# A change to a kernel

A Trainium2 kernel in raw Bass. Each change is traced through the code before it is run; then its result is given, and at the end why.

## The inputs

From the reference program:

~~~python
kernel_name = 'mk_decoder_postln_d4_seqx_r8_0d83ea'
~~~

The reference program's inputs, by name, type and shape:

~~~text
x: float32 [32, 64, 256]
ctx_512: float32 [32, 64, 64]
L0_attn_wq: float32 [256, 256]
L0_attn_bq: float32 [256]
L0_attn_wk: float32 [256, 256]
L0_attn_bk: float32 [256]
L0_attn_wv: float32 [256, 256]
L0_attn_bv: float32 [256]
L0_attn_wg: float32 [256, 256]
L0_attn_bg: float32 [256]
L0_attn_wo: float32 [256, 256]
L0_attn_bo: float32 [256]
L0_attn_gn_w: float32 [256]
L0_attn_gn_b: float32 [256]
L0_attn_gamma: float32 [16]
L0_xattn_q_norm_w: float32 [256]
L0_xattn_k_norm_w: float32 [64]
L0_xattn_w_out: float32 [256, 256]
L0_ffn_router_w: float32 [64, 256]
L0_ffn_w1: float32 [64, 96, 256]
L0_ffn_v1: float32 [64, 96, 256]
L0_ffn_w2: float32 [64, 96, 256]
L1_attn_Wq: float32 [256, 256]
L1_attn_Wk: float32 [256, 256]
L1_attn_Wv: float32 [256, 256]
L1_attn_Wo: float32 [256, 256]
L1_attn_gate: float32 [1, 16, 1, 1]
L1_xattn_Wq: float32 [256, 256]
L1_xattn_Wkv_expand: float32 [512, 64]
L1_xattn_Wout: float32 [256, 256]
L1_ffn_weight: float32 [256, 256]
L1_ffn_bias: float32 [256]
L2_attn_in_proj_w: float32 [256, 8512]
L2_attn_conv_w: float32 [4352, 4]
L2_attn_conv_b: float32 [4352]
L2_attn_dt_bias: float32 [64]
L2_attn_A_log: float32 [64]
L2_attn_D_param: float32 [64]
L2_attn_norm_w: float32 [4096]
L2_attn_out_proj_w: float32 [4096, 256]
L2_xattn_Wq: float32 [2048, 256]
L2_xattn_w_kc_q: float32 [16, 128, 192]
L2_xattn_w_kc_kv: float32 [16, 128, 64]
L2_xattn_W_qr: float32 [16, 192, 64]
L2_xattn_W_kr: float32 [16, 64, 64]
L2_xattn_Wo: float32 [256, 2048]
L2_ffn_w_gate_up: float32 [2048, 256]
L2_ffn_w_down: float32 [256, 1024]
L3_attn_wq: float32 [256, 256]
L3_attn_bq: float32 [256]
L3_attn_wk: float32 [256, 256]
L3_attn_bk: float32 [256]
L3_attn_wv: float32 [256, 256]
L3_attn_bv: float32 [256]
L3_attn_wo: float32 [256, 256]
L3_attn_bo: float32 [256]
L3_ffn_Wg: float32 [256, 8]
L3_ffn_W1: float32 [8, 256, 352]
L3_ffn_W3: float32 [8, 256, 352]
L3_ffn_W2: float32 [8, 352, 256]
L3_ffn_sw1: float32 [256, 352]
L3_ffn_sw3: float32 [256, 352]
L3_ffn_sw2: float32 [352, 256]
~~~

## The kernel

This version passes the check below. Parts that the changes do not touch are left out, as marked.

~~~python
from contextlib import ExitStack
import numpy as np
import concourse.bass as bass
from concourse import mybir
LAYERS = (0, 1, 2, 3, 4, 5, 6, 7, 8, 9, 10, 11)
F32 = mybir.dt.float32
ALU = mybir.AluOpType
ACT = mybir.ActivationFunctionType
AX = mybir.AxisListType
B, S, D, DC = 32, 64, 256, 64
TOK = B * S
P = 128
NT = TOK // P
# ... lines 14 to 20 stand in the diff
    def s(self, name):
        assert name in self.base, name
        self.used.add(name)
        return self.sems[name]
    def after(self, name, n):
        return self.sems[name], self.base[name] + n
# ... lines 27 to 54 left out
        self.tensor, self.at = tensor, 0
    def take(self, dims, rows=P):
        n = int(np.prod(dims))
        assert self.at + n <= self.tensor.shape[1], (self.at, n, self.tensor.shape)
        ap = self.tensor[0:rows, self.at:self.at + n]
        self.at += n
        if len(dims) > 1:
            names = "abcdef"[:len(dims)]
            ap = ap.rearrange("p (" + " ".join(names) + ") -> p " + " ".join(names),
                              **{k: v for k, v in zip(names[1:], dims[1:])})
        return ap
# ... lines 66 to 71 left out
def attn_places(m, ar):
    m.xc, m.xT, m.r = ar.take([m.chains, D]), ar.take([m.chains, 2, P]), ar.take([m.chains, D])
    m.bn, m.stat = ar.take([m.chains, 6]), ar.take([m.chains, 16])
    m.qm, m.qT, m.kT = ar.take([m.chains, 2, 2, 4, S]), ar.take([m.chains, 2, P]), ar.take([m.chains, 2, P])
    m.pr, m.pT = ar.take([m.chains, 1024]), ar.take([m.chains, 1024])
    m.o, m.oT = ar.take([m.chains, D]), ar.take([m.chains, D])
    m.mx, m.sums, m.rinv = ar.take([m.chains, 16]), ar.take([m.chains, 16]), ar.take([m.chains, 16])
    m.cb = ar.take([m.chains, DC])
def full_places(m, ar, twice=2 * 2 * P):
    attn_places(m, ar)
    m.vd, place = ar.take([m.chains, 2, 8, 2, HD]), ar.take([m.chains, twice])
    if twice == 2 * DC:
        m.cb2 = place
    elif twice == 3 * P:
        m.ctxT = place[0:DC]
# ... lines 87 to 95 stand in the diff
    m.vd_ctx = m.vd
    m.qn, m.qk = ar.take([m.chains, D + DC]), ar.take([m.chains, 2 * D])
    m.qt1, m.qt2 = m.pr[:, :, 0:D + DC], m.pr[:, :, 512:512 + D + DC]
# ... lines 99 to 112 left out
def l10_places(m, ar):
    full_places(m, ar, 2 * DC)
    m.vd_ctx = m.vd.rearrange("p j b u e d -> p j (b u e d)").rearrange("p j (b u e d) -> p j b u e d", b=2, u=16, e=2)
    m.km8 = [m.qm.rearrange("p j a b c s -> p j a (b c) s"), ar.take([m.chains, 2, 8, S])]
# ... lines 117 to 122 stand in the diff
def dve_residual_norm(dve, m, L, i, y_name, y_of, scale_of=None):
# ... lines 124 to 129 stand in the diff
    for j in range(m.chains):
        T = i + j
        dve.wait_ge(*L.after("r_kept", T + 1))
# ... lines 133 to 135 left out
    for j in range(m.chains):
        dve.bn_aggr(m.stat[:, j, 0:2], m.bn[:, j, :]).then_inc(L.s("aggr_ready"), 1)
    for j in range(m.chains):
        T = i + j
# ... lines 140 to 142 left out
        T = i + j
# ... lines 144 to 152 left out
def act_xT(act, m, L, i):
    for j in range(m.chains):
        act.wait_ge(*L.after("xT_ready", i + j + 1))
        act.copy(m.xT[:, j], m.work(j)[:, 0:D].rearrange("p (h t) -> p h t", h=2)).then_inc(L.s("xT_kept"), 1)
def pe_projT(pe, m, out, w, j, dup=None):
    for h in range(2):
        for k in range(2):
            ins = pe.matmul(out[:, h * P:(h + 1) * P], w[:, k, h * P:(h + 1) * P], m.xT[:, j, k, :],
                            start=(k == 0), stop=(k == 1))
    return ins
def act_xT_twice(act, m, L, i):
    for j in range(m.chains):
        act.wait_ge(*L.after("xT_ready", i + j + 1))
        act.copy(m.xT[:, j], m.work(j)[:, 0:D].rearrange("p (h t) -> p h t", h=2))
        act.copy(m.xTd[:, j].rearrange("p h b (e s) -> p (h b) e s", e=2),
                 m.work(j)[:, 0:D].rearrange("p (a s) -> p a s", s=S).unsqueeze(2).to_broadcast([P, 4, 2, S]))\
           .then_inc(L.s("xT_kept"), 1)
def pe_v_twice(pe, m, j, w, bias=None):
    for b in range(2):
        out = m.work(j)[:, b * D:(b + 1) * D]
        for k in range(2):
            ins = pe.matmul(out, m.xTd[:, j, k, b, :], w[:, k, :], start=(k == 0), stop=(k == 1 and bias is None))
        if bias is not None:
            ins = pe.matmul(out, m.ones_row[0:1, :], bias, start=False, stop=True)
    return ins
def act_v_blocks(act, m, L, i):
    for j in range(m.chains):
        act.wait_ge(*L.after("v_ready", i + j + 1))
        for h2 in range(2):
            rows = slice(64 * h2, 64 * h2 + 64)
            ins = act.copy(m.vd[rows, j, :, :, h2, :],
                           m.work(j)[rows, :].rearrange("p (b u e d) -> p b u e d", b=2, u=8, e=2)[:, :, :, h2, :])
        ins.then_inc(L.s("v_kept"), 1)
def act_context_blocks(act, m, L, i, loaded):
    for j in range(m.chains):
        act.wait_ge(*loaded(i, j))
        for h2 in range(2):
            rows = slice(64 * h2, 64 * h2 + 64)
            for b in range(2):
                dst = m.vd_ctx[rows, j, b].rearrange("p (v c) e d -> p v c e d", c=2)[:, :, :, h2, :]
# ... lines 193 to 196 left out
def pe_scores_full(pe, m, L, i):
    for j in range(m.chains):
        T = i + j
        pe.wait_ge(*L.after("qm_ready", T + 1))
        pe.wait_ge(*L.after("kT_kept", T + 1))
        pe.wait_ge(*L.after("v_kept", T + 1))
        pe_pause(pe, m, j, 1)
        pe_products(pe, m, j, 0, m.qT[:, j].rearrange("p h t -> p (h t)"), m.qm).then_inc(L.s("scores_ready"), 1)
# ... lines 205 to 208 left out
        rows = slice(64 * g, 64 * g + 64)
# ... lines 210 to 215 left out
def pe_pv_full(pe, m, L, i):
    for j in range(m.chains):
        T = i + j
        pe.wait_ge(*L.after("pT_kept0", T + 1))
        pe.wait_ge(*L.after("pT_kept1", T + 1))
        pe.wait_ge(*L.after("v_kept", T + 1))
        for u in range(8):
            for b in range(2):
                ins = pe.matmul(m.work(j)[64 * b:64 * b + 64, u * 32:(u + 1) * 32], m.pT[:, j, u * P + 64 * b:u * P + 64 * b + 64],
                                m.vd[:, j, b, u].rearrange("p e d -> p (e d)"), start=True, stop=True)
        ins.then_inc(L.s("o_ready"), 1)
def dve_o_full(dve, m, L, i, scaled=True):
    for j in range(m.chains):
        T = i + j
        dve.wait_ge(*L.after("o_ready", T + 1))
        if scaled:
            dve.wait_ge(*L.after("rinv_ready", T + 1))
            ins = dve.tensor_tensor(m.o[:, j, :].rearrange("p (h d) -> p h d", d=HD),
                                    m.work(j)[:, 0:D].rearrange("p (h d) -> p h d", d=HD),
                                    m.rinv[:, j, :].unsqueeze(2).to_broadcast([P, H, HD]), ALU.mult)
        else:
            ins = dve.tensor_copy(m.o[:, j, :], m.work(j)[:, 0:D])
        ins.then_inc(L.s("o_kept"), 1)
def pe_out_full(pe, m, L, i, wo, bias=None):
    for j in range(m.chains):
        pe.wait_ge(*L.after("oT_kept", i + j + 1))
        for half in range(2):
            ins = pe.matmul(m.work(j)[:, 0:D], m.oT[:, j, half * P:(half + 1) * P], wo[:, half, :],
                            start=(half == 0), stop=(half == 1 and bias is None))
        if bias is not None:
            ins = pe.matmul(m.work(j)[:, 0:D], m.ones_row[0:1, :], bias, start=False, stop=True)
        ins.then_inc(L.s("y_ready"), 1)
def pe_proj(pe, m, out, w, j, bias=None):
    for k in range(2):
        ins = pe.matmul(out, m.xT[:, j, k, :], w[:, k, :], start=(k == 0), stop=(k == 1 and bias is None))
    if bias is not None:
        ins = pe.matmul(out, m.ones_row[0:1, :], bias, start=False, stop=True)
    return ins
# ... lines 254 to 264 left out
def dve_qmask(dve, m, L, j, src, mask, qm=None, name="qm_ready", heads=4):
    qm = m.qm if qm is None else qm
    for half in range(2):
        ins = dve.tensor_tensor(qm[:, j, half],
                                src[:, half * P:(half + 1) * P].rearrange("p (b s) -> p b s", b=2).unsqueeze(2)
                                .to_broadcast([P, 2, heads, S]),
                                mask[:, 0:heads].unsqueeze(1).unsqueeze(3).to_broadcast([P, 2, heads, S]), ALU.mult)
    ins.then_inc(L.s(name), 1)
def pe_scores(pe, m, L, i):
    for j in range(m.chains):
        T = i + j
        pe.wait_ge(*L.after("qm_ready", T + 1))
        pe.wait_ge(*L.after("kT_kept", T + 1))
        pe.wait_ge(*L.after("v_kept", T + 1))
        pe_scores_of(pe, m, j, m.qm, m.kT).then_inc(L.s("scores_ready"), 1)
def pe_pT(pe, m, L, i, name="exp_ready"):
# ... lines 281 to 293 left out
def pe_pv(pe, m, L, i, width, v_of):
    for j in range(m.chains):
        T = i + j
        pe.wait_ge(*L.after("pT_kept0", T + 1))
        pe.wait_ge(*L.after("pT_kept1", T + 1))
        pe.wait_ge(*L.after("v_kept", T + 1))
        for b in range(2):
            for u in range(8):
                rows = slice(64 * b, 64 * b + 64)
                ins = pe.matmul(m.obank(j, b)[:, u * width:(u + 1) * width], m.pT[rows, j, u * P:(u + 1) * P],
                                v_of(rows, j, u), start=True, stop=True)
        ins.then_inc(L.s("o_ready"), 1)
def v_mha(m):
    return lambda rows, j, u: m.v[rows, j, u * 32:(u + 1) * 32]
def dve_o(dve, m, L, i, shared, scaled=True):
    for j in range(m.chains):
        T = i + j
# ... lines 311 to 330 left out
def pe_oT(pe, m, L, i, name="o_kept"):
# ... lines 332 to 340 left out
def pe_out(pe, m, L, i, wo, bias=None):
    for j in range(m.chains):
        pe.wait_ge(*L.after("oT_kept", i + j + 1))
        for b in range(2):
            out = m.work(j)[b * 64:(b + 1) * 64, 0:D]
            for h2 in range(2):
                ins = pe.matmul(out, m.oT[:, j, b * P + h2 * 64:b * P + h2 * 64 + 64], wo[:, h2, :],
                                start=(h2 == 0), stop=(h2 == 1 and bias is None))
            if bias is not None:
                ins = pe.matmul(out, m.ones_row[0:1, 0:64], bias, start=False, stop=True)
        ins.then_inc(L.s("y_ready"), 1)
def dve_softmax(dve, m, L, i, causal):
    for j in range(m.chains):
        T = i + j
        dve.wait_ge(*L.after("scores_ready", T + 1))
        for g in range(2):
            sc = m.bank(j, g)[:, :].rearrange("p (f r k) -> p f r k", f=2, r=4)
            pr = m.pr[:, j, :].rearrange("p (f g r k) -> p f g r k", f=2, g=2, r=4)[:, :, g]
# ... lines 359 to 369 left out
    for j in range(m.chains):
        T = i + j
        dve.wait_ge(*L.after("max_ready", T + 1))
        if causal:
            pr = m.pr[:, j, :].rearrange("p (r k) -> p r k", k=S)
            ins = dve.tensor_tensor(pr, pr, m.mx[:, j, :].unsqueeze(2).to_broadcast([P, 16, S]), ALU.subtract)
        else:
            for g in range(2):
                sc = m.bank(j, g)[:, :].rearrange("p (f r k) -> p f r k", f=2, r=4)
                pr = m.pr[:, j, :].rearrange("p (f g r k) -> p f g r k", f=2, g=2, r=4)[:, :, g]
# ... lines 380 to 385 left out
        ins = act.activation(m.pr[:, j, :], m.pr[:, j, :], ACT.Exp)
        ins.then_inc(L.s("exp_ready"), 1)
def dve_sums(dve, m, L, i):
# ... lines 389 to 392 left out
    for j in range(m.chains):
        dve.wait_ge(*L.after("sum_ready", i + j + 1))
# ... lines 395 to 403 stand in the diff
    w = m.w
    with pe.Fori(0, NT // m.chains) as r:
        i = m.chains * r
        pe_xT(pe, m, L, i)
        for j in range(m.chains):
# ... lines 409 to 421 stand in the diff
        for j in range(m.chains):
# ... lines 423 to 453 stand in the diff
            act.wait_ge(*L.after("g_kept", i + j + 1))
            act.activation(m.gE[:, j], m.gT[:, j], ACT.Tanh, scale=0.5).then_inc(L.s("g_exp"), 1)
# ... lines 456 to 489 stand in the diff
            dve.tensor_reduce(m.s1[:, j, :], o3, AX.X, ALU.add).then_inc(L.s("s1_ready"), 1)
# ... lines 491 to 495 left out
        for j in range(m.chains):
            dve.wait_ge(*L.after("centred", i + j + 1))
            dve.tensor_tensor(m.o2[:, j, :], m.o[:, j, :], m.o[:, j, :], ALU.mult).then_inc(L.s("sq_ready"), 1)
        for j in range(m.chains):
            dve.wait_ge(*L.after("sq_ready", i + j + 1))
            dve.tensor_reduce(m.s1[:, j, :], m.o2[:, j, :].rearrange("p (r d) -> p r d", d=HD), AX.X, ALU.add)\
               .then_inc(L.s("s2_ready"), 1)
        for j in range(m.chains):
            dve.wait_ge(*L.after("gvar_ready", i + j + 1))
            dve.tensor_scalar(m.sums[:, j, :], m.bank(j, 0)[:, 32:48], LN_EPS, None, ALU.add).then_inc(L.s("gvar_kept"), 1)
        for j in range(m.chains):
            dve.wait_ge(*L.after("grstd_ready", i + j + 1))
            o3 = m.o[:, j, :].rearrange("p (r d) -> p r d", d=HD)
            dve.tensor_tensor(o3, o3, m.rinv[:, j, :].unsqueeze(2).to_broadcast([P, 16, HD]), ALU.mult)\
# ... lines 510 to 536 stand in the diff
        for j in range(m.chains):
# ... lines 538 to 548 left out
def l1_sync(sp, m, L):
    with sp.Fori(0, NT // m.chains) as r:
# ... lines 551 to 557 stand in the diff
    pe.wait_ge(m.s_w[1], 16 * m.n_w[1])
    with pe.Fori(0, NT // m.chains) as r:
# ... lines 560 to 569 left out
        pe_out_full(pe, m, L, i, m.w["l1_wo"])
def l1_act(act, m, L):
# ... lines 572 to 583 stand in the diff
            act.copy(m.qT[:, j], m.proj(j)[:, 0:D].rearrange("p (h t) -> p h t", h=2)).then_inc(L.s("kT_kept"), 1)
# ... lines 585 to 587 left out
def l1_dve(dve, m, L):
    w = m.w
    dve.memset(m.vd, 0.0).then_inc(L.s("v_zeroed"), 1)
    dve.wait_ge(m.s_w[1], 16 * m.n_w[1])
    with dve.Fori(0, NT // m.chains) as r:
# ... lines 593 to 620 left out
        for j in range(m.chains):
            dve.wait_ge(*L.after("kT_kept", i + j + 1))
# ... lines 623 to 626 left out
        dve_o_full(dve, m, L, i)
        dve_residual_norm(dve, m, L, i, "y_ready", lambda j: m.work(j)[:, 0:D])
# ... lines 629 to 636 stand in the diff
        for j in range(m.chains):
# ... lines 638 to 667 left out
def l3_act(act, m, L):
    act.wait_ge(m.s_w[3], 16 * m.n_w[3])
    act.activation(m.gsig[:, :], m.w["l3_gate"][:, :], ACT.Exp, scale=-1.0).then_inc(L.s("gate_exp"), 1)
# ... lines 671 to 676 stand in the diff
            act.wait_ge(*L.after("neg_ready", i + j + 1))
# ... lines 678 to 681 left out
def l3_dve(dve, m, L):
    w = m.w
    dve.memset(m.vd, 0.0).then_inc(L.s("v_zeroed"), 1)
# ... lines 685 to 692 left out
    with dve.Fori(0, NT // m.chains) as r:
        i = m.chains * r
        for j in range(m.chains):
            dve.wait_ge(*L.after("q_ready", i + j + 1))
            src = m.proj(j)[:, :].rearrange("p (x h b s) -> p x h b s", x=2, h=2, b=2)
            dve.tensor_tensor(m.rt1[:, j, :].rearrange("p (a s) -> p a s", s=S), m.proj(j)[:, :].rearrange("p (a s) -> p a s", s=S),
                              w["l3_cos"][:, :].unsqueeze(1).to_broadcast([P, 8, S]), ALU.mult)
            dst = m.rt2[:, j, :].rearrange("p (x h b s) -> p x h b s", x=2, h=2, b=2)
# ... lines 701 to 741 left out
        for j in range(m.chains):
            dve.wait_ge(*L.after("coef_ready", i + j + 1))
            pr = m.pr[:, j, :].rearrange("p (r k) -> p r k", k=S)
# ... lines 745 to 751 left out
        for j in range(m.chains):
            dve.wait_ge(*L.after("lin_part", i + j + 1))
            dve.wait_ge(*L.after("soft_part", i + j + 1))
            dve.tensor_tensor(m.pr[:, j, :], m.pr[:, j, :], m.pr2[:, j, :], ALU.add).then_inc(L.s("p_ready"), 1)
        dve_pT(dve, m, L, i)
        dve_o_full(dve, m, L, i, scaled=False)
        dve_residual_norm(dve, m, L, i, "y_ready", lambda j: m.work(j)[:, 0:D])
def plain_pool(pool, m, L):
# ... lines 760 to 767 stand in the diff
    n.update({"ctx_loaded%d" % j: 16 * NT // 4 for j in range(4)})
    n["v_zeroed"] = 1
    return n
def l4_sync(sp, m, L):
    with sp.Fori(0, NT // m.chains) as r:
# ... lines 773 to 779 stand in the diff
    pe.wait_ge(m.s_w[4], 16 * m.n_w[4])
    with pe.Fori(0, NT // m.chains) as r:
        i = m.chains * r
        pe_xT(pe, m, L, i)
        for j in range(m.chains):
# ... lines 785 to 795 left out
            ins.then_inc(L.s("v_ready"), 1)
# ... lines 797 to 800 left out
        pe_out_full(pe, m, L, i, w["l4_wo"])
def l4_act(act, m, L):
# ... lines 803 to 808 stand in the diff
            act.copy(m.qT[:, j], m.proj(j)[:, 0:D].rearrange("p (h t) -> p h t", h=2)).then_inc(L.s("kT_kept"), 1)
        act_v_blocks(act, m, L, i)
# ... lines 811 to 813 left out
def l4_dve(dve, m, L):
    dve.memset(m.vd, 0.0).then_inc(L.s("v_zeroed"), 1)
# ... lines 816 to 830 left out
def l5_pe(pe, m, L):
# ... lines 832 to 838 left out
    with pe.Fori(0, NT // m.chains) as r:
        i = m.chains * r
        pe_xT(pe, m, L, i)
        for j in range(m.chains):
            pe.wait_ge(*L.after("xT_kept", i + j + 1))
            pe_proj(pe, m, m.proj(j)[:, 0:D], m.ternT, j, m.w["l5_b"][0:1, :]).then_inc(L.s("y_ready"), 1)
def l5_act(act, m, L):
    act.wait_ge(*L.after("ternT_ready", 1))
# ... lines 847 to 852 stand in the diff
# ... lines 853 to 886 left out
def l9_pe(pe, m, L):
    w = m.w
    pe.wait_ge(m.s_w[9], 16 * m.n_w[9])
    with pe.Fori(0, NT // m.chains) as r:
# ... lines 891 to 898 left out
        for j in range(m.chains):
            pe.wait_ge(*L.after("krope_parts", i + j + 1))
            pe_v_twice(pe, m, j, w["l9_wv"], w["l9_bv"][0:1, :]).then_inc(L.s("v_ready"), 1)
# ... lines 902 to 905 left out
        pe_out_full(pe, m, L, i, w["l9_wo"], w["l9_bo"][0:1, :])
def l9_act(act, m, L):
# ... lines 908 to 913 stand in the diff
        act_pT(act, m, L, i)
        act_oT(act, m, L, i)
def l9_dve(dve, m, L):
    w = m.w
    dve.memset(m.vd, 0.0).then_inc(L.s("v_zeroed"), 1)
# ... lines 919 to 921 left out
        for name, ready, bias, bank, t in (("rope_parts", "q_ready", "l9_bq", lambda j: m.proj(j), m.rt1),
                                           ("krope_parts", "k_ready", "l9_bk", lambda j: m.bank(j, 0), m.rt2)):
# ... lines 924 to 961 left out
    m.xc, m.r, m.bn, m.stat = ar.take([2, D]), ar.take([2, D]), ar.take([2, 6]), ar.take([2, 16])
# ... lines 963 to 999 left out
        ins = pe.matmul(out, w["l2_first_half"][:, :], m.sel[:, 8 * c:8 * c + 8, :], start=False, stop=True)
    ins.then_inc(L.s("places_ready"), 1)
    for T in range(NT):
# ... lines 1003 to 1066 left out
    for T in range(NT):
        ins = dve.max(m.top[:, T, :], m.lg[:, T, :])
    then(ins)
    for T in range(NT):
        ins = dve.match_replace(out=m.tmp[:, T, :], in_to_replace=m.top[:, T, :], in_values=m.lg[:, T, :], imm_value=-3e38)
# ... lines 1072 to 1092 left out
        ins = dve.scalar_tensor_tensor(m.tmp[:, 8 * c:8 * c + 8, :].rearrange("p t e -> p (t e)"), m.flat(3 + c), 1.0,
                                       m.sel[:, 8 * c:8 * c + 8, :].rearrange("p t e -> p (t e)"), ALU.add, ALU.mult)
    then(ins)
    then(dve.tensor_scalar(m.posm[:, :, :], m.tmp[:, :, :], -1.0, None, ALU.add))
    for T in range(NT):
# ... lines 1098 to 1152 left out
CHUNKS = ((0, 128), (128, 128), (256, 96))
# ... lines 1154 to 1167 left out
    m.r, m.bn, m.stat = ar.take([2, D]), ar.take([2, 6]), ar.take([2, 16])
# ... lines 1169 to 1174 left out
        ar.take([NT]) for _ in range(11))
# ... lines 1176 to 1206 left out
    at, rows = CHUNKS[c]
# ... lines 1208 to 1290 left out
    rows = CHUNKS[c][1]
# ... lines 1292 to 1367 left out
    for T in range(NT):
        pool.indirect_dma_start(x_rows, bass.IndirectOffsetOnAxis(ap=m.idx_put[:, T:T + 1].bitcast(u32), axis=0),
                                m.x[:, T, :], None).then_inc(L.s("scattered"), 16)
# ... lines 1371 to 1378 left out
    for T in range(NT):
# ... lines 1380 to 1389 left out
def l6_names():
# ... lines 1391 to 1395 left out
    n.update({k: GROUPS * CT for k in ("x_ready6", "g_ready6", "x2T_ready", "diff_ready", "yT_ready", "out_added",
                                       "conv0", "x_tanh", "g_tanh", "decay_kept", "hid_sq", "conv1", "conv2", "conv3",
                                       "x2_kept", "g2_kept", "xdt_kept", "hid2_kept", "hid4_kept", "spread", "weighted",
# ... lines 1399 to 1414 stand in the diff
def channel_steps(eng, body):
# ... lines 1416 to 1441 left out
def l6_pe(pe, m, L):
    w = m.w
    X, G, XT, DF, OUT = m.flat(0), m.flat(1), m.flat(2), m.flat(3), 6
    pe.wait_ge(m.s_w[6], 16 * m.n_w[6])
    with pe.Fori(0, GROUPS) as g:
# ... lines 1447 to 1453 left out
        for side, bank in enumerate((X, G)):
# ... lines 1455 to 1463 left out
        def step(s, q, u, on):
# ... lines 1465 to 1490 left out
            if on(2):
                v = (u - 2) % 4
                pe.wait_ge(*L.after("xdt_kept", n - 1))
# ... lines 1494 to 1507 stand in the diff
                c0 = isinstance(s, int) and s == 3
# ... lines 1509 to 1520 left out
def l6_act(act, m, L):
    X, G, DF = m.flat(0), m.flat(1), m.flat(3)
# ... lines 1523 to 1530 left out
        act.activation(m.dta, m.dta, ACT.Ln, bias=1.0).then_inc(L.s("dt_ln"), 1)
        act.wait_ge(*L.after("bc_ready", g + 1))
        for side, bank in enumerate((X, G)):
# ... lines 1534 to 1537 left out
        act.activation(m.bct, m.bcy, ACT.Tanh, scale=0.5).then_inc(L.s("bc_tanh"), 1)
# ... lines 1539 to 1570 left out
def l6_dve(dve, m, L):
# ... lines 1572 to 1577 stand in the diff
        dve.wait_ge(*L.after("dt_ready", g + 1))
# ... lines 1579 to 1587 left out
        l6_conv(dve, m, L, "bc_conv", g, [w["l6_cbc"][:, a, :] for a in range(2)], [m.bcy[:, a, :] for a in range(2)], [X, G])
# ... lines 1589 to 1596 stand in the diff
# ... lines 1597 to 1612 left out
            if on(2):
                v = (u - 2) % 4
# ... lines 1615 to 1624 stand in the diff
        channel_steps(dve, step)
# ... lines 1626 to 1628 left out
        for t in range(4):
            dve.scalar_tensor_tensor(m.r4[:, t, :], m.flat(6 + t // 2)[:, (t % 2) * D:(t % 2 + 1) * D], m.rv[:, t:t + 1],
                                     m.xs[:, t, :], ALU.mult, ALU.add).then_inc(L.s("r_kept"), 1)
        dve_norm4_tail(dve, m, L, g)
def l6_pool(pool, m, L):
    w = m.w
    pool.wait_ge(m.s_w[6], 16 * m.n_w[6])
    with pool.Fori(0, GROUPS) as g:
        pool.wait_ge(*L.after("dA_kept", g + 1))
        pool.wait_ge(*L.after("cb_kept", g + 1))
        def step(s, q, u, on):
# ... lines 1640 to 1646 left out
            if on(1):
                v = (u - 1) % 4
# ... lines 1649 to 1657 stand in the diff
                pool.wait_ge(*L.after("out_loaded%d" % v, (qq + 1 + 8 * g) * 16))
                if not (isinstance(s, int) and s < 4):
                    pool.wait_ge(*L.after("out_added", n - 3))
                pool.tensor_tensor(m.wos[:, v % 2, :], w["l6_out"][:, v, 0:D], w["l6_out"][:, v, D + 1:D + 2].to_broadcast([P, D]),
                                   ALU.mult).then_inc(L.s("wo_scaled"), 1)
# ... lines 1663 to 1688 left out
    ar.at = start
# ... lines 1690 to 1692 left out
    m.r, m.bn, m.stat = ar.take([2, D]), ar.take([2, 6]), ar.take([2, 16])
# ... lines 1694 to 1696 left out
    ar.at = start
    m.pr, m.pT, m.oc = ar.take([2, 1024]), ar.take([2, 1024]), ar.take([2, 8, P])
# ... lines 1699 to 1913 left out
                dve.tensor_tensor(m.r[:, j, :], m.bank(j, 2)[:, 0:D], m.xs[:, 2 * u + j, :], ALU.add).then_inc(L.s("r_kept"), 1)
# ... lines 1915 to 1933 left out
        ins = act.copy(m.xsT[:, h, :], banks[h])
# ... lines 1935 to 1937 left out
        dve.tensor_tensor(m.r4[:, q, :], y_of(q), m.xs[:, q, :], ALU.add).then_inc(L.s("r_kept"), 1)
# ... lines 1939 to 2020 left out
def l10_sync(sp, m, L):
    with sp.Fori(0, NT // m.chains) as r:
# ... lines 2023 to 2029 stand in the diff
    pe.wait_ge(m.s_w[10], 16 * m.n_w[10])
    with pe.Fori(0, NT // m.chains) as r:
        i = m.chains * r
        pe_xT(pe, m, L, i)
        for f in range(ROUNDS):
# ... lines 2035 to 2054 left out
            for j in range(m.chains):
# ... lines 2056 to 2058 left out
                pe.wait_ge(*L.after("v_kept", i + j + 1))
# ... lines 2060 to 2065 left out
def l10_act(act, m, L):
# ... lines 2067 to 2072 stand in the diff
            for j in range(m.chains):
                n = ROUNDS * i + m.chains * f + j
                act.wait_ge(*L.after("shift_ready", n + 1))
                act.activation(m.pr[:, j, :], m.pr[:, j, :], ACT.Exp).then_inc(L.s("exp_ready"), 1)
            for j in range(m.chains):
                n = ROUNDS * i + m.chains * f + j
                act.wait_ge(*L.after("pT_ready", n + 1))
                act.copy(m.pT[:, j, 0:512], m.bank(j, 0)).then_inc(L.s("pT_kept0"), 1)
def l10_dve(dve, m, L):
# ... lines 2082 to 2084 left out
    with dve.Fori(0, NT // m.chains) as r:
# ... lines 2086 to 2093 left out
        for f in range(ROUNDS):
# ... lines 2095 to 2118 left out
            for j in range(m.chains):
                n = ROUNDS * i + m.chains * f + j
                dve.wait_ge(*L.after("pT_ready", n + 1))
                dve.tensor_copy(m.pT[:, j, 512:1024], m.bank(j, 1)).then_inc(L.s("pT_kept1"), 1)
            for j in range(m.chains):
# ... lines 2124 to 2126 left out
                dve.tensor_tensor(m.o[:, j, f * P:(f + 1) * P].rearrange("p (h d) -> p h d", d=8),
                                  m.work(j)[:, 0:P].rearrange("p (h d) -> p h d", d=8),
                                  m.rinv[:, j, :].unsqueeze(2).to_broadcast([P, 16, 8]), ALU.mult)\
# ... lines 2130 to 2135 stand in the diff
    0: (l0_names, l0_places, {"tensor": l0_pe, "scalar": l0_act, "vector": l0_dve, "gpsimd": l0_pool}),
# ... lines 2137 to 2154 left out
def build(nc, dram, out, scratch):
    with ExitStack() as ctx:
        def sb(name, shape, dt=F32):
            return ctx.enter_context(nc.sbuf_tensor(name, shape, dt))
        x_sb, ident, mhalf, ones_row, pause = (sb("x", [P, NT, D]), sb("ident", [P, P]), sb("mhalf", [P, 16]),
                                               sb("ones_row", [1, P]), sb("pause", [P, 1]))
        work_sb = sb("work", [P, WORK_WORDS])
# ... lines 2162 to 2167 left out
        first, *stages = stage_semaphores(nc, ctx, [{"x_written": 16}] + [LAYER_PARTS[n][0]() for n in LAYERS])
        plan = []
        n_loaded = [0, 0]
        for at, layer in enumerate(LAYERS):
# ... lines 2172 to 2179 left out
            else:
                m.chains = 2
                m.bank = lambda j, n: psum[:, 4 * j + n]
                m.work = lambda j: psum[:, 4 * j + 2]
                m.proj = lambda j: psum[:, 4 * j + 3]
# ... lines 2185 to 2190 stand in the diff
            m.ctx_tiles, m.ctxT_d = Tiles(dram["ctx"]), dram["ctxT"]
# ... lines 2192 to 2253 left out
        for parts, L, m in plan:
# ... lines 2255 to 2262 left out
    return (np.arange(length, dtype=np.float32)[:, None] * inv[None, :]).astype(np.float32)
# ... lines 2264 to 2309 left out
def layout(a):
    def kn(w):
        return w.reshape(-1, P, w.shape[1]).transpose(1, 0, 2)
    def cols(v):
        return v.reshape(-1, P).T
    def h2_major(w):
        return w.reshape(8, 2, HD, w.shape[1]).transpose(0, 2, 1, 3).reshape(P, 2, w.shape[1])
    def h2_cols(w):
        return w.reshape(w.shape[0], 8, 2, HD).transpose(0, 2, 1, 3).reshape(w.shape[0], D)
# ... lines 2319 to 2322 left out
    def all_rows(v):
        return np.broadcast_to(v.reshape(1, -1), (P, v.size))
    t = a["ctx_512"].reshape(NT, 2, S, DC).transpose(3, 0, 1, 2)
    ctxT = np.concatenate([np.stack([t, t], 3).reshape(DC, NT, 2 * P), t.reshape(DC, NT, P)], 2).reshape(DC, NT * 3 * P)
# ... lines 2327 to 2338 stand in the diff
    o["l3_wo"] = kn(a["L1_attn_Wo"].T)
    o["l3_gate"] = all_rows(a["L1_attn_gate"])
# ... lines 2341 to 2395 left out
~~~

## The check

Each version is built for the chip and then run in the instruction-level simulator with its race detector on. The run must end, and the outputs must be finite and agree with the reference within bounds. A version can fail by a data race, a semaphore race, a deadlock, NaN or inf, wrong values, a read of memory that it has not written, or a refusal by the build. The simulator fills memory that was never written with NaN and refuses most reads of bytes that still belong to an earlier tile.

## Change 1, to the kernel above

~~~diff
--- before.py
+++ after.py
@@ -14,7 +14,7 @@
 H, HD = 16, 16
 LN_EPS = 1e-5
 NEG = -1e30
-FOUR_CHAINS = (1, 4, 9, 10)
+FOUR_CHAINS = (0, 1, 4, 9, 10)
 class Layer:
     def __init__(self, sems, base):
         self.sems, self.base, self.used = sems, base, set()
@@ -87,9 +87,9 @@
     else:
         m.xTd = place.rearrange("p j (h b t) -> p j h b t", h=2, b=2)
 def l0_places(m, ar):
-    attn_places(m, ar)
-    m.v, m.o2 = ar.take([m.chains, D]), ar.take([m.chains, D])
-    m.s1, m.lng, m.decay = ar.take([m.chains, 16]), ar.take([8]), ar.take([8 * S])
+    full_places(m, ar)
+    m.o2 = m.r
+    m.s1, m.lng, m.decay = ar.take([m.chains, 16]), ar.take([H]), ar.take([H * S])
     m.gT, m.gE = ar.take([m.chains, 2, P]), ar.take([m.chains, 2, P])
 def l1_places(m, ar):
     full_places(m, ar, 2 * DC)
@@ -117,6 +117,10 @@
 def pool_copy_x(pool, m, L, T, j):
     pool.wait_ge(*L.after("x_written", T + 1 - m.chains))
     pool.tensor_copy(m.xc[:, j, :], m.x[:, T, :]).then_inc(L.s("x_copied"), 1)
+def act_copy_x(act, m, L, i):
+    for j in range(m.chains):
+        act.wait_ge(*L.after(m.chain_free, i + j + 1 - m.chains))
+        act.copy(m.xc[:, j, :], m.x[:, bass.ds(i + j, 1), :].rearrange("p a d -> p (a d)")).then_inc(L.s("x_copied"), 1)
 def pool_rstd(pool, m, L, T, j):
     pool.wait_ge(*L.after("var_ready", T + 1))
     pool.tensor_tensor(m.stat[:, j, 3:4], m.stat[:, j, 2:3], m.mhalf[:, 0:1], ALU.pow).then_inc(L.s("rstd_ready"), 1)
@@ -124,6 +128,7 @@
     for j in range(m.chains):
         T = i + j
         dve.wait_ge(*L.after(y_name, T + 1))
+        dve.wait_ge(*L.after("x_written", T + 1 - m.chains))
         dve.tensor_tensor(m.r[:, j, :], y_of(j), m.xc[:, j, :], ALU.add).then_inc(L.s("r_kept"), 1)
     dve_norm_tail(dve, m, L, i)
 def dve_norm_tail(dve, m, L, i):
@@ -395,9 +400,9 @@
         dve.reciprocal(m.rinv[:, j, :], m.sums[:, j, :]).then_inc(L.s("rinv_ready"), 1)
 def l0_names():
     n = per_tile(*CORE, "xT_ready", "xT_kept", "q_ready", "v_ready", "p_ready", "s1_ready", "mean_ready", "centred",
-                 "sq_ready", "s2_ready", "gvar_ready", "gvar_kept", "grstd_ready", "normed", "g_kept",
+                 "sq_ready", "s2_ready", "gvar_ready", "gvar_kept", "grstd_ready", "normed", "g_ready", "g_kept",
                  "g_exp", "gate_ready", "affine_ready")
-    n.update({"lng_ready": 1, "dist_ready": 8, "decay_exp": 1, "decay_ready": 1, "qT_part": 2 * NT})
+    n.update({"lng_ready": 1, "v_zeroed": 1, "dist_ready": H, "decay_exp": 1, "decay_ready": 1})
     return n
 def l0_pe(pe, m, L):
     pe.wait_ge(m.s_w[0], 16 * m.n_w[0])
@@ -409,13 +414,15 @@
             pe.wait_ge(*L.after("xT_kept", i + j + 1))
             pe_projT(pe, m, m.proj(j)[:, 0:D], w["l0_wq"], j)
             pe_projT(pe, m, m.proj(j)[:, D:2 * D], w["l0_wk"], j).then_inc(L.s("q_ready"), 1)
-            pe_proj(pe, m, m.work(j)[:, 0:D], w["l0_wv"], j, w["l0_bv"][0:1, :])
-            pe_projT(pe, m, m.work(j)[:, D:2 * D], w["l0_wg"], j).then_inc(L.s("v_ready"), 1)
+            pe_v_twice(pe, m, j, w["l0_wv"], w["l0_bv"][0:1, :]).then_inc(L.s("v_ready"), 1)
+        for j in range(m.chains):
+            pe.wait_ge(*L.after("kT_kept", i + j + 1))
+            pe_projT(pe, m, m.proj(j)[:, 0:D], w["l0_wg"], j).then_inc(L.s("g_ready"), 1)
         for j in range(m.chains):
             pe.wait_ge(*L.after("g_kept", i + j + 1))
-        pe_scores(pe, m, L, i)
+        pe_scores_full(pe, m, L, i)
         pe_pT(pe, m, L, i, "p_ready")
-        pe_pv(pe, m, L, i, 32, v_mha(m))
+        pe_pv_full(pe, m, L, i)
         for j in range(m.chains):
             pe.wait_ge(*L.after("s1_ready", i + j + 1))
             pe.matmul(m.bank(j, 0)[:, 0:16], m.blk[:, :], m.s1[:, j, :], start=True, stop=True).then_inc(L.s("mean_ready"), 1)
@@ -423,31 +430,32 @@
             pe.wait_ge(*L.after("s2_ready", i + j + 1))
             pe.matmul(m.bank(j, 0)[:, 32:48], m.blk[:, :], m.s1[:, j, :], start=True, stop=True).then_inc(L.s("gvar_ready"), 1)
         pe_oT(pe, m, L, i, "normed")
-        pe_out(pe, m, L, i, w["l0_wo"], w["l0_bo"][0:1, :])
+        pe_out_full(pe, m, L, i, w["l0_wo"], w["l0_bo"][0:1, :])
 def l0_act(act, m, L):
     w = m.w
     act.wait_ge(m.s_w[0], 16 * m.n_w[0])
+    act.wait_ge(*L.after("v_zeroed", 1))
     act.activation(m.lng[:, :], m.gam[:, :], ACT.Ln).then_inc(L.s("lng_ready"), 1)
-    act.wait_ge(*L.after("dist_ready", 8))
+    act.wait_ge(*L.after("dist_ready", H))
     act.activation(m.decay[:, :], m.decay[:, :], ACT.Exp).then_inc(L.s("decay_exp"), 1)
     with act.Fori(0, NT // m.chains) as r:
         i = m.chains * r
-        act_xT(act, m, L, i)
+        act_copy_x(act, m, L, i)
+        act_xT_twice(act, m, L, i)
         for j in range(m.chains):
             act.wait_ge(*L.after("q_ready", i + j + 1))
             for h in range(2):
                 act.activation(m.qT[:, j, h, :], m.proj(j)[:, h * P:(h + 1) * P], ACT.Identity,
-                               bias=m.w["l0_bq"][:, h:h + 1]).then_inc(L.s("qT_part"), 1)
+                               bias=m.w["l0_bq"][:, h:h + 1])
             for h in range(2):
                 ins = act.activation(m.kT[:, j, h, :], m.proj(j)[:, D + h * P:D + (h + 1) * P], ACT.Identity,
                                      bias=m.w["l0_bk"][:, h:h + 1])
             ins.then_inc(L.s("kT_kept"), 1)
-        for j in range(m.chains):
-            act.wait_ge(*L.after("v_ready", i + j + 1))
-            act.copy(m.v[:, j, :], m.work(j)[:, 0:D]).then_inc(L.s("v_kept"), 1)
-        for j in range(m.chains):
+        act_v_blocks(act, m, L, i)
+        for j in range(m.chains):
+            act.wait_ge(*L.after("g_ready", i + j + 1))
             for h in range(2):
-                ins = act.activation(m.gT[:, j, h, :], m.work(j)[:, D + h * P:D + (h + 1) * P], ACT.Identity,
+                ins = act.activation(m.gT[:, j, h, :], m.proj(j)[:, h * P:(h + 1) * P], ACT.Identity,
                                      bias=m.w["l0_bg"][:, h:h + 1])
             ins.then_inc(L.s("g_kept"), 1)
         for j in range(m.chains):
@@ -456,34 +464,31 @@
         act_pT(act, m, L, i)
 def l0_dve(dve, m, L):
     w = m.w
+    dve.memset(m.vd, 0.0).then_inc(L.s("v_zeroed"), 1)
     dve.wait_ge(*L.after("lng_ready", 1))
-    for u in range(8):
+    for u in range(H):
         dve.tensor_scalar(m.decay[:, u * S:(u + 1) * S], m.dist[:, :], m.lng[:, u:u + 1], None, ALU.mult)\
            .then_inc(L.s("dist_ready"), 1)
     dve.wait_ge(*L.after("decay_exp", 1))
     dec = m.decay[:, :].rearrange("p (u k) -> p u k", k=S)
-    dve.tensor_tensor(dec, dec, m.tril[:, :].unsqueeze(1).to_broadcast([P, 8, S]), ALU.mult).then_inc(L.s("decay_ready"), 1)
+    dve.tensor_tensor(dec, dec, m.tril[:, :].unsqueeze(1).to_broadcast([P, H, S]), ALU.mult).then_inc(L.s("decay_ready"), 1)
     dve.wait_ge(*L.after("decay_ready", 1))
     with dve.Fori(0, NT // m.chains) as r:
         i = m.chains * r
         for j in range(m.chains):
-            dve.wait_ge(*L.after("qT_part", (i + j + 1) * 2))
-            dve_qmask(dve, m, L, j, m.qT[:, j].rearrange("p h t -> p (h t)"), m.w["hmask_one"])
+            dve.wait_ge(*L.after("kT_kept", i + j + 1))
+            dve_qmask(dve, m, L, j, m.kT[:, j].rearrange("p h t -> p (h t)"), m.w["hmask_one"])
         for j in range(m.chains):
             dve.wait_ge(*L.after("scores_ready", i + j + 1))
             for g in range(2):
-                for f in range(2):
-                    sc = m.bank(j, g)[:, f * 256:(f + 1) * 256].rearrange("p (a b k) -> p a b k", a=2, b=2)
-                    u = f * 4 + g * 2
-                    pr = m.pr[:, j, u * P:(u + 2) * P].rearrange("p (a b k) -> p a b k", a=2, b=2)
-                    dm = m.decay[:, u * S:(u + 2) * S].rearrange("p (a k) -> p a k", a=2).unsqueeze(2).to_broadcast([P, 2, 2, S])
-                    ins = dve.tensor_tensor(pr, sc, dm, ALU.mult)
+                pr, dec = (t.rearrange("p (f g r k) -> p f g r k", f=2, g=2, r=4)[:, :, g] for t in (m.pr[:, j, :], m.decay))
+                ins = dve.tensor_tensor(pr, m.bank(j, g).rearrange("p (f r k) -> p f r k", f=2, r=4), dec, ALU.mult)
             ins.then_inc(L.s("p_ready"), 1)
         for j in range(m.chains):
             dve.wait_ge(*L.after("g_exp", i + j + 1))
             dve.scalar_tensor_tensor(m.gE[:, j], m.gE[:, j], 1.0, m.gT[:, j], ALU.add, ALU.mult).then_inc(L.s("gate_ready"), 1)
         dve_pT(dve, m, L, i)
-        dve_o(dve, m, L, i, False, scaled=False)
+        dve_o_full(dve, m, L, i, scaled=False)
         for j in range(m.chains):
             dve.wait_ge(*L.after("o_kept", i + j + 1))
             o3 = m.o[:, j, :].rearrange("p (r d) -> p r d", d=HD)
@@ -510,27 +515,19 @@
                .then_inc(L.s("normed"), 1)
         for j in range(m.chains):
             dve.wait_ge(*L.after("oT_ready", i + j + 1))
-            src = m.bank(j, 1)[:, 0:D].rearrange("p (b e q) -> p b e q", b=2, e=2)
-            dst = m.o2[:, j, :].rearrange("p (b e q) -> p b e q", b=2, e=2)
             for e in range(2):
-                ins = dve.tensor_scalar(dst[:, :, e], src[:, :, e], w["l0_gnw"][:, e:e + 1], w["l0_gnb"][:, e:e + 1],
+                ins = dve.tensor_scalar(m.o2[:, j, e * P:(e + 1) * P], m.bank(j, 1)[:, e * P:(e + 1) * P], w["l0_gnw"][:, e:e + 1], w["l0_gnb"][:, e:e + 1],
                                         ALU.mult, ALU.add)
             ins.then_inc(L.s("affine_ready"), 1)
         for j in range(m.chains):
             dve.wait_ge(*L.after("affine_ready", i + j + 1))
             dve.wait_ge(*L.after("gate_ready", i + j + 1))
-            a = m.o2[:, j, :].rearrange("p (b e q) -> p b e q", b=2, e=2)
-            gt = m.gE[:, j].rearrange("p e (b q) -> p b e q", b=2)
-            dst = m.oT[:, j, :].rearrange("p (b e q) -> p b e q", b=2, e=2)
-            for e in range(2):
-                ins = dve.scalar_tensor_tensor(dst[:, :, e], a[:, :, e], 0.5, gt[:, :, e], ALU.mult, ALU.mult)
-            ins.then_inc(L.s("oT_kept"), 1)
+            dve.scalar_tensor_tensor(m.oT[:, j, :], m.o2[:, j, :], 0.5, m.gE[:, j].rearrange("p e t -> p (e t)"),
+                                     ALU.mult, ALU.mult).then_inc(L.s("oT_kept"), 1)
         dve_residual_norm(dve, m, L, i, "y_ready", lambda j: m.work(j)[:, 0:D])
 def l0_pool(pool, m, L):
     with pool.Fori(0, NT // m.chains) as r:
         i = m.chains * r
-        for j in range(m.chains):
-            pool_copy_x(pool, m, L, i + j, j)
         for j in range(m.chains):
             pool.wait_ge(*L.after("gvar_kept", i + j + 1))
             pool.tensor_tensor(m.rinv[:, j, :], m.sums[:, j, :], m.mhalf[:, 0:16], ALU.pow).then_inc(L.s("grstd_ready"), 1)
@@ -551,7 +548,7 @@
         i = m.chains * r
         for j in range(m.chains):
             T = i + j
-            sp.wait_ge(*L.after("x_written", T + 1 - m.chains))
+            sp.wait_ge(*L.after(m.chain_free, T + 1 - m.chains))
             sp.dma_start(m.cb[:, j, :], m.ctx_tiles[T]).then_inc(L.s("ctx_loaded%d" % j), 16)
             sp.dma_start(m.cb2[:, j, :], m.ctx_twice[T]).then_inc(L.s("ctx_loaded%d" % j), 16)
 def l1_pe(pe, m, L):
@@ -572,12 +569,13 @@
     act.wait_ge(*L.after("v_zeroed", 1))
     with act.Fori(0, NT // m.chains) as r:
         i = m.chains * r
+        act_copy_x(act, m, L, i)
         for j in range(m.chains):
             T = i + j
             act.wait_ge(*L.after("x_copied", T + 1))
             act.activation(m.oT[:, j, :], m.xc[:, j, :], ACT.Square, accum_out=m.stat[:, j, 4:5]).then_inc(L.s("xss_ready"), 1)
             act.wait_ge(*ctx_twice_after(m, L, i, j))
-            act.activation(m.r[:, j, 0:DC], m.cb[:, j, :], ACT.Square, accum_out=m.stat[:, j, 5:6]).then_inc(L.s("css_ready"), 1)
+            act.activation(m.pT[:, j, 0:DC], m.cb[:, j, :], ACT.Square, accum_out=m.stat[:, j, 5:6]).then_inc(L.s("css_ready"), 1)
         act_context_blocks(act, m, L, i, lambda i, j: ctx_twice_after(m, L, i, j))
         for j in range(m.chains):
             act.wait_ge(*L.after("qkT_ready", i + j + 1))
@@ -629,8 +627,6 @@
 def l1_pool(pool, m, L):
     with pool.Fori(0, NT // m.chains) as r:
         i = m.chains * r
-        for j in range(m.chains):
-            pool_copy_x(pool, m, L, i + j, j)
         for j in range(m.chains):
             pool.wait_ge(*L.after("ms_ready", i + j + 1))
             pool.tensor_tensor(m.stat[:, j, 8:10], m.stat[:, j, 6:8], m.mhalf[:, 0:2], ALU.pow).then_inc(L.s("rms_ready"), 1)
@@ -671,6 +667,7 @@
     act.wait_ge(*L.after("v_zeroed", 1))
     with act.Fori(0, NT // m.chains) as r:
         i = m.chains * r
+        act_copy_x(act, m, L, i)
         act_xT_twice(act, m, L, i)
         act_v_blocks(act, m, L, i)
         for j in range(m.chains):
@@ -760,8 +757,6 @@
     with pool.Fori(0, NT // m.chains) as r:
         i = m.chains * r
         for j in range(m.chains):
-            pool_copy_x(pool, m, L, i + j, j)
-        for j in range(m.chains):
             pool_rstd(pool, m, L, i + j, j)
 def l4_names():
     n = per_tile(*CORE, *SOFTMAX, "scores_kept", "xT_ready", "xT_kept", "q_ready", "v_ready")
@@ -773,7 +768,7 @@
         i = m.chains * r
         for j in range(m.chains):
             T = i + j
-            sp.wait_ge(*L.after("x_written", T + 1 - m.chains))
+            sp.wait_ge(*L.after(m.chain_free, T + 1 - m.chains))
             sp.dma_start(m.ctxT[:, j, :], m.ctxT_d[:, bass.ds(T * 3 * P, 3 * P)]).then_inc(L.s("ctx_loaded%d" % j), 16)
 def l4_pe(pe, m, L):
     w = m.w
@@ -803,6 +798,7 @@
     act.wait_ge(*L.after("v_zeroed", 1))
     with act.Fori(0, NT // m.chains) as r:
         i = m.chains * r
+        act_copy_x(act, m, L, i)
         act_xT(act, m, L, i)
         for j in range(m.chains):
             act.wait_ge(*L.after("q_ready", i + j + 1))
@@ -847,6 +843,7 @@
     act.copy(m.ternT[:, :, :], m.bank(0, 0)[:, :].rearrange("p (k o) -> p k o", k=2)).then_inc(L.s("ternT_kept"), 1)
     with act.Fori(0, NT // m.chains) as r:
         i = m.chains * r
+        act_copy_x(act, m, L, i)
         act_xT(act, m, L, i)
 def l5_dve(dve, m, L):
     w = m.w["l5_w"]
@@ -908,6 +905,7 @@
     act.wait_ge(*L.after("v_zeroed", 1))
     with act.Fori(0, NT // m.chains) as r:
         i = m.chains * r
+        act_copy_x(act, m, L, i)
         act_xT_twice(act, m, L, i)
         act_v_blocks(act, m, L, i)
         act_exp(act, m, L, i)
@@ -1399,16 +1397,17 @@
                                        "wo_scaled", "sq_summed")})
     for u in range(4):
         n["in_loaded%d" % u] = n["out_loaded%d" % u] = 16 * GROUPS * CT // 4
-    n["a_exp"] = 1
+    n["a_exp"] = n["cb_zeroed"] = 1
     return n
 def l6_places(m, ar):
     group_places(m, ar)
     m.dtv, m.dta, m.dt, m.dA = (ar.take([4, MH]) for _ in range(4))
     m.aexp = ar.take([MH])
-    m.bcy, m.bct, m.bc2, m.cbm = ar.take([2, 512]), ar.take([2, 512]), ar.take([2, 512]), ar.take([4, S])
+    m.bcy, m.bct, m.bc2, m.cbm = ar.take([2, 512]), ar.take([2, 512]), ar.take([2, 512]), ar.take([4, 2, S])
     m.y, m.th, m.x2 = ar.take([2, 512]), ar.take([2, 512]), ar.take([4, 512])
     m.tg, m.g2 = ar.take([2, 512]), ar.take([4, 512])
-    m.xdt, m.da_i, m.ed, m.sx = ar.take([2, 512]), ar.take([2, 512]), ar.take([2, 512]), ar.take([2, 512])
+    m.xdt, m.da_i, m.ed = ar.take([2, 512]), ar.take([2, 512]), ar.take([2, 512])
+    m.sx = ar.take([2, 4, 2, 2, S])
     m.h2, m.h4, m.sq, m.acc = ar.take([2, 512]), ar.take([4, 512]), ar.take([2, 512]), ar.take([2, 512])
     m.wos = ar.take([2, D])
     m.ms, m.rv, m.ones_col = ar.take([4]), ar.take([4]), ar.take([1])
@@ -1494,14 +1493,11 @@
                 pe.wait_ge(*L.after("weighted", n - 1))
                 if on(3):
                     pe.wait_ge(*L.after("hid2_kept", n - 2))
-                pe.matmul(m.flat(4)[:, 511:512], m.ident[:, :], m.ident[:, 0:1], start=True, stop=True)
                 for t in range(4):
-                    for b in range(2):
-                        rows = slice(64 * b, 64 * b + 64)
-                        for e in range(2):
-                            at = (2 * t + e) * S
-                            ins = pe.matmul(m.flat(4 + b)[64 * e:64 * e + 64, t * S:(t + 1) * S], m.xdt[rows, v % 2, at:at + S],
-                                            m.sx[rows, v % 2, at:at + S], start=True, stop=True)
+                    for e in range(2):
+                        at = (2 * t + e) * S
+                        ins = pe.matmul(m.flat(4)[64 * e:64 * e + 64, t * P:(t + 1) * P], m.xdt[:, v % 2, at:at + S],
+                                        m.sx[:, v % 2, t, e].rearrange("p b i -> p (b i)"), start=True, stop=True)
                 ins.then_inc(L.s("yT_ready"), 1)
             if on(3):
                 v = (u - 3) % 4
@@ -1572,6 +1568,8 @@
     w = m.w
     X, G, XT, DF = m.flat(0), m.flat(1), m.flat(2), m.flat(3)
     dve.memset(m.ones_col, 1.0)
+    dve.memset(m.cbm, 0.0).then_inc(L.s("cb_zeroed"), 1)
+    dve.wait_ge(*L.after("cb_zeroed", 1))
     dve.wait_ge(m.s_w[6], 16 * m.n_w[6])
     dve.wait_ge(*L.after("a_exp", 1))
     with dve.Fori(0, GROUPS) as g:
@@ -1589,8 +1587,11 @@
         dve.wait_ge(*L.after("bc_tanh", g + 1))
         dve.scalar_tensor_tensor(m.bc2, m.bct, 1.0, m.bcy, ALU.add, ALU.mult).then_inc(L.s("bc_kept"), 1)
         dve.wait_ge(*L.after("cb_ready", g + 1))
-        dve.tensor_tensor(m.cbm, DF[:, 0:4 * S].rearrange("p (t i) -> p t i", t=4), w["l6_mask"].unsqueeze(1).to_broadcast([P, 4, S]),
-                          ALU.mult).then_inc(L.s("cb_kept"), 1)
+        for b in range(2):
+            rows = slice(64 * b, 64 * b + 64)
+            ins = dve.tensor_tensor(m.cbm[rows, :, b, :], DF[rows, 0:4 * S].rearrange("p (t i) -> p t i", t=4),
+                                    w["l6_mask"][rows].unsqueeze(1).to_broadcast([64, 4, S]), ALU.mult)
+        ins.then_inc(L.s("cb_kept"), 1)
         def step(s, q, u, on):
             n = CT * g + s
             if on(0):
@@ -1615,10 +1616,8 @@
                 qq = q if u >= 2 else q - 1
                 dve.wait_ge(*L.after("out_loaded%d" % v, (qq + 1 + 8 * g) * 16))
                 dve.wait_ge(*L.after("yT_ready", n - 1))
-                for b in range(2):
-                    x4, h4 = (a.rearrange("p (t b i) -> p t b i", t=4, b=2)[:, :, b, :] for a in (m.x2[:, v, :], m.h2[:, v % 2, :]))
-                    ins = dve.scalar_tensor_tensor(h4, x4, w["l6_out"][:, v, D:D + 1],
-                                                   m.flat(4 + b)[:, 0:256].rearrange("p (t i) -> p t i", t=4), ALU.mult, ALU.add)
+                ins = dve.scalar_tensor_tensor(m.h2[:, v % 2, :], m.x2[:, v, :], w["l6_out"][:, v, D:D + 1], m.flat(4),
+                                               ALU.mult, ALU.add)
                 ins.then_inc(L.s("hid2_kept"), 1)
                 dve.wait_ge(*L.after("hid2_kept", n - 1))
                 dve.tensor_tensor(m.h4[:, v, :], m.h2[:, v % 2, :], m.g2[:, v, :], ALU.mult).then_inc(L.s("hid4_kept"), 1)
@@ -1649,9 +1648,11 @@
                 pool.wait_ge(*L.after("decay_kept", n))
                 if on(3):
                     pool.wait_ge(*L.after("yT_ready", n - 2))
-                pool.tensor_tensor(m.sx[:, v % 2, :].rearrange("p (t e i) -> p t e i", t=4, e=2),
-                                   m.ed[:, v % 2, :].rearrange("p (t e i) -> p t e i", t=4, e=2),
-                                   m.cbm.unsqueeze(2).to_broadcast([P, 4, 2, S]), ALU.mult).then_inc(L.s("weighted"), 1)
+                for e in range(2):
+                    ins = pool.tensor_tensor(m.sx[:, v % 2, :, e],
+                                             m.ed[:, v % 2, :].rearrange("p (t e i) -> p t e i", t=4, e=2)[:, :, e].unsqueeze(2)
+                                             .to_broadcast([P, 4, 2, S]), m.cbm, ALU.mult)
+                ins.then_inc(L.s("weighted"), 1)
             if on(2):
                 v = (u - 2) % 4
                 qq = q if u >= 2 else q - 1
@@ -2023,7 +2024,7 @@
         i = m.chains * r
         for j in range(m.chains):
             T = i + j
-            sp.wait_ge(*L.after("x_written", T + 1 - m.chains))
+            sp.wait_ge(*L.after(m.chain_free, T + 1 - m.chains))
             sp.dma_start(m.cb2[:, j, :], m.ctx_twice[T]).then_inc(L.s("ctx_loaded%d" % j), 16)
             sp.dma_start(m.kT[:, j], m.dram["ctxT32"][:, :, bass.ds(T * P, P)]).then_inc(L.s("ctx_loaded%d" % j), 16)
 def l10_pe(pe, m, L):
@@ -2067,6 +2068,7 @@
     act.wait_ge(*L.after("v_zeroed", 1))
     with act.Fori(0, NT // m.chains) as r:
         i = m.chains * r
+        act_copy_x(act, m, L, i)
         act_xT(act, m, L, i)
         act_context_blocks(act, m, L, i, lambda i, j: ctx_twice_after(m, L, i, j))
         for f in range(ROUNDS):
@@ -2130,6 +2132,7 @@
                    .then_inc(L.s("o_kept"), 1)
         for j in range(m.chains):
             dve.wait_ge(*L.after("o_kept", ROUNDS * i + m.chains + j + 1))
+            dve.wait_ge(*L.after("x_written", i + j + 1 - m.chains))
             dve.tensor_tensor(m.r[:, j, :], m.o[:, j, :], m.xc[:, j, :], ALU.add).then_inc(L.s("r_kept"), 1)
         dve_norm_tail(dve, m, L, i)
 LAYER_PARTS = {
@@ -2185,6 +2188,7 @@
                 m.obank = lambda j, b: psum[:, 4 * j + (2 if b == 0 else 0)]
             m.flat = lambda n: psum[:, n]
             m.psum = psum
+            m.chain_free = "x_written" if at == 0 else "r_kept"
             places(m, Arena(work_sb))
             m.dram, m.scratch = dram, scratch
             m.ctx_twice = Tiles(dram["ctx2"])
@@ -2327,12 +2331,12 @@
     o = {"x": a["x"].reshape(TOK, D), "ctx": a["ctx_512"].reshape(TOK, DC), "ctxT": ctxT}
     o["ctx2"] = np.broadcast_to(a["ctx_512"].reshape(NT, 1, 2, S, DC), (NT, 2, 2, S, DC)).transpose(0, 1, 3, 2, 4).reshape(TOK, 2 * DC)
     o["l0_wq"], o["l0_wk"], o["l0_wv"] = (kn(a["L0_attn_" + n]) for n in ("wq", "wk", "wv"))
-    o["l0_wg"] = kn(h2_cols(a["L0_attn_wg"]))
-    o["l0_wo"] = h2_major(a["L0_attn_wo"])
+    o["l0_wg"] = kn(a["L0_attn_wg"])
+    o["l0_wo"] = kn(a["L0_attn_wo"])
     o["l0_bq"], o["l0_bk"] = cols(a["L0_attn_bq"]), cols(a["L0_attn_bk"])
-    o["l0_bg"], o["l0_gnw"], o["l0_gnb"] = (cols(h2_cols(a["L0_attn_" + n].reshape(1, D))) for n in ("bg", "gn_w", "gn_b"))
+    o["l0_bg"], o["l0_gnw"], o["l0_gnb"] = (cols(a["L0_attn_" + n]) for n in ("bg", "gn_w", "gn_b"))
     o["l0_bv"], o["l0_bo"] = (a["L0_attn_" + n].reshape(1, D) for n in ("bv", "bo"))
-    o["l0_gam"] = np.repeat(a["L0_attn_gamma"].reshape(8, 2).T, S, axis=0)
+    o["l0_gam"] = all_rows(a["L0_attn_gamma"])
     o["l1_qw"], o["l1_kw"] = all_rows(a["L0_xattn_q_norm_w"]), all_rows(a["L0_xattn_k_norm_w"])
     o["l1_wo"] = kn(a["L0_xattn_w_out"].T)
     o["l3_wq"], o["l3_wk"], o["l3_wv"] = (kn(a["L1_attn_" + n].T) for n in ("Wq", "Wk", "Wv"))
~~~

### Trace

**Step 1. Hunks in order.**
- FOUR_CHAINS gains layer 0, so four tiles fly there with two PSUM banks each.
- l0_places: full_places (vd, xTd), `m.o2 = m.r`, lng [16], decay [1024].
- act_copy_x: ACT copies x into xc behind `m.chain_free`; dve_residual_norm gains an `x_written` wait.
- l0 names, pe, act, dve, pool: token-major scores with masked k in qm, block v in vd, g through proj, natural head order; pool copy removed.
- l1, l3, l4, l5, l9, l10: pool copy goes, act_copy_x comes; SP waits use chain_free; l1's Square scratch moves from r to pT.
- l6: cbm [4,2,S] zeroed, sx [2,4,2,2,S], yT in flat(4) alone, pause matmul removed.
- build: chain_free is `x_written` for the first layer, else `r_kept`; layout: wg, wo, bg, gnw, gnb, gam natural.

**Step 2. Does xc get overwritten early?** The last reader of xc is `dve.tensor_tensor(m.r..., y_of(j), m.xc...)`, which increments r_kept. With four chains, tile 4 waits base+1, which is tile 0's r_kept. PE's transposes of xc precede y_ready, hence r_kept. The slot is free.

**Step 3. Is the x tile written by the previous layer?** l1, T=0 waits r_kept base-3, which is l0's tile 12. Before that increment DVE waited on x_written for T=12, value base+9, covering tiles 0 to 8. T=3 waits for tile 15, which implies 12 written. T=4 waits l1's tile 0, which waited x_written base-3, 13 tiles; T=15 waits l1's tile 11, which waited base+8. Each covers its tile. ACT also waits v_zeroed first, a DVE memset issued after l0's DVE loop. Layer 0 waits x_written base-3 on the initial load; the loader's lines are left out, though the earlier two-chain wait was likewise below the full 16.

**Step 4. Is r still guarded?** The old guard was the pool copy's x_written wait. Now r could be rewritten while the norm tail reads it; `dve.wait_ge(*L.after("x_written", T + 1 - m.chains))` sits just before the write, and l10 has its own copy of it. In l1 ACT formerly scribbled on r before that point; it now uses pT[:, j, 0:DC]. PE's reads of pT for the previous tile precede o_ready and so r_kept. l1's ACT write of stat column 4 can overlap the old norm tail, but the printed tail columns are 0:2, 2:3 and 3:4. Disjoint.

**Step 5. o2 = r in layer 0.** Squares go to o2 at sq_ready, are reduced at s2_ready, then affine rewrites o2 after oT_ready, then oT reads it, then r is written after y_ready. On the next trip, is the old r still being read when squares arrive? Layer 0's chain_free is x_written, so xc, scores and o all come after that read. That closes it.

**Step 6. PSUM in layer 0.** The four-chain map of work, proj and bank is left out. PE writes q and k to proj, then v to work with no wait after q_ready; that needs work and proj in different banks. g returns to proj[:, 0:D] after kT_kept, whose ACT reads of q and k are finished. Scores take both banks after qm_ready, v_kept and g_kept, so v and g have been read. o goes to work after both pT_kept; mean at 0:16 follows s1_ready; oT in bank 1 is read before affine_ready; y follows oT_kept. Every reuse has a wait. No circular wait: ACT's order xT, q, v, g matches PE's.

**Step 7. Values in layer 0.** qT is q, qm is k masked; rows are (b, query), columns of bank g are (f, r, k), so head = 8f+4g+r. pr is viewed as (f g r k), natural head order. decay[:, u*64] uses lng[:, u] from `all_rows(gamma)`, 16 columns; dist_ready counts H=16 in names, loop and wait. Transposing pr block u gives rows (e,k), columns (b,q); vd[:, j, b, u] is block diagonal over e, zeroed before ACT waits v_zeroed. o is (b,q) by natural D. Transposed half e lands at e*P, matching `cols` of gnw and gnb, gE's [2,P], and `kn(wo)[:, half]`. Consistent throughout. m.gam's allocation is left out; a width fixed at 8 there would matter.

**Step 8. Dropped qT_part.** PE reads qT after kT_kept, whose increment sits on ACT's later instruction; the Trainium skill's PSUM page says ScalarE's queue is strict FIFO, and the increment is on an engine instruction. DVE now reads kT, not qT, after the same semaphore.

**Step 9. Arena across layers.** Four-chain words up to vd: 3160, 7256 after qm, 9304 after qT and kT, 17496, 19544, 19736, 19992, 22040. l0's xTd is 22040 to 24088. l1's SP writes cb2 from 22040, 128 words a tile, all inside chain 0's xTd; tile 0 waits r_kept of tile 12, the last user of chain 0. l10 over l9 is alike, and kT[j] matches its chain. l4's ctxT starts at 22040, beyond l3's half-size common part at 11020; l3's extras are left out. l0 ends at 24088+64+16+1024+1024+1024 = 27240 words; WORK_WORDS is left out, as is l6's full sum, which grows by 256+1024.

**Step 10. l6 arithmetic.** `sx[:, v % 2, t, e]` is [P,2,64], 128 moving columns. cbm is zero off its own batch, written for rows 64b only at [:, b], so the K=128 product gives batch b in columns t*128+64b. h2 takes x2 as (t b i), the same order. All of flat(4) is written: four t by two column halves. Ones outside the block are ed times zero; the same ed values entered before against the masked triangle, so no new infinity arises. cb_zeroed is 1, waited on by DVE itself before cbm's block writes.

**Step 11. l6 hazards.** Is the removed pause matmul needed? It preceded products on 64-row slices, that is row tiles. The new products use all 128 rows, and differ only in column halves 64e; the Trainium skill's PSUM page lets different column tiles share a bank on disjoint partitions. Each start=True clears bits, not data, and nothing accumulates there. PE waits hid2_kept n-2 before rewriting flat(4); DVE waits yT_ready n-1. Pool's two writes end in one increment; pool waits yT_ready n-2 before slot v%2. Pool reads only SBUF. The mask product has one PSUM input and starts every operand at partition 64b. Legal.

**Step 12. Removed pool work.** Pool's first waits are now gvar_kept, ms_ready or var_ready, all downstream of x_copied, which ACT increments once per tile. Nothing waits on pool for the copy.

**Step 13. Weighing.** No printed line leads to a failure. The riskiest new access is DVE's write of r, which could now come while the old norm tail still reads r, closed by the x_written wait in dve_residual_norm. Remaining doubt lies in left-out allocations: the bank map, gam's width and WORK_WORDS. The forecast is a pass.

Verdict before the run: it passes the check (chance of passing: 77 in 100).

### Result

The version passed the check.

## Why change 1 passed

A near version failed with a data race:

~~~text
RaceCondition: Single-core race (core 0)
WRITE(work) without proper synchronization with prior op WRITE(work) which is Activation instruction #215, but this WRITE is only synchronized with Activation instructions through #211.
Prior Instruction I-5019 : ACT Activation wait:S[x_copied_or_dt_ready_or_kv_parts_or_gu_ready]>=R[Activation_tmp_5016] out=[dt.float32@work_set+18520:[[27500, 128], [1, 256]], dt.float32@work_set+3100:[[27500, 128], [1, 1]]] in=[dt.float32@work_set:[[27500, 128], [1, 256]], 0, 1, 0] func=ActivationFunctionType.Square  update:S[xT_ready_or_xss_ready_or_tanh_ready_or_bc_conv3_or_kvT_kept]++1
[cut]
~~~

From that version to this one:

~~~diff
--- before.py
+++ after.py
@@ -576,5 +576,5 @@
             act.activation(m.oT[:, j, :], m.xc[:, j, :], ACT.Square, accum_out=m.stat[:, j, 4:5]).then_inc(L.s("xss_ready"), 1)
             act.wait_ge(*ctx_twice_after(m, L, i, j))
-            act.activation(m.oT[:, j, 0:DC], m.cb[:, j, :], ACT.Square, accum_out=m.stat[:, j, 5:6]).then_inc(L.s("css_ready"), 1)
+            act.activation(m.pT[:, j, 0:DC], m.cb[:, j, :], ACT.Square, accum_out=m.stat[:, j, 5:6]).then_inc(L.s("css_ready"), 1)
         act_context_blocks(act, m, L, i, lambda i, j: ctx_twice_after(m, L, i, j))
         for j in range(m.chains):
~~~

`m.oT[:, j, :]` and `m.pT[:, j, 0:DC]` are throwaway outputs of l1's two Square activations; the printed lines take their results through `accum_out`. The passing version holds because these outputs do not overlap.

In the near version both wrote `m.oT`. The message names the first Square as prior instruction: it updates `xss_ready`, and its output starts at word 18520, which is oT at j=0 in the four-chain layout. Its accumulator at 3100 is `stat` column 4. The later WRITE is cut from the message, but the versions differ in one line, the output of the second Square, and with that line changed the race is gone: the later WRITE is the second Square. Between the two stands only `act.wait_ge(*ctx_twice_after(m, L, i, j))`, a wait on loaded context, not on `xss_ready`. The deciding rule: two ACT writes to the same bytes need between them a wait that covers the first, or an explicit drain; that WRITE was ordered only through #211 and the prior one is #215.

Moving to `m.pT` removes the overlap. pT's earlier readers on PE finish before o_ready, hence before the `r_kept` behind `act_copy_x`, whose `x_copied` the Squares wait on. The old scratch, `m.r`, was protected in the earlier kernel by the pool copy's `x_written` wait. Behind `r_kept` the old norm tail could still read r; no run of that variant is shown.

On a chip. No chip run of this version is shown, and a pass in the simulator leaves that open.

The trace in hindsight. The forecast was right. Step 4 came closest to deciding it: it follows the move from r to pT and closes pT against PE's old reads. It did not ask whether the two ACT Squares may share a buffer, the risk that the near run shows, so its reasons are incomplete. Steps 6, 7 and 9 left doubts on unseen lines: the bank map, gam's width and WORK_WORDS. The pass settles these for the simulator. The message's row step of 27500 words also exceeds the 27240 counted for layer 0; recounting from 22040 gives 2048+64+16+1024+1024+1024 more, which agrees.

To carry over. When a throwaway output is moved to another buffer, check it against the neighbouring writes of the same engine as well as against other engines' readers: in this check, overlapping ACT writes with neither a wait that covers the first nor an explicit drain between them are a race.
